# A change to a kernel

A Trainium2 kernel in raw Bass. Each change is traced through the code before it is run; then its result is given, and at the end why.

## The inputs

The reference program's inputs, by name, type and shape:

~~~text
L0_attn_inputs: float32 [32, 256, 128]
L0_attn_Wq: float32 [128, 64]
L0_attn_Wk: float32 [128, 64]
L0_attn_Wg1: float32 [128, 16]
L0_attn_Wg2: float32 [16, 64]
L0_attn_Wv: float32 [128, 128]
L0_attn_Wg: float32 [128, 128]
L0_attn_bg: float32 [128]
L0_attn_Wo: float32 [128, 128]
L0_ffn_router_w: float32 [8, 128]
L0_ffn_w1: float32 [8, 128, 256]
L0_ffn_w2: float32 [8, 256, 128]
~~~

## The kernel

This version passes the check below. Parts that the changes do not touch are left out, as marked.

~~~python
from contextlib import ExitStack
import concourse.bass as bass
from concourse import mybir
ALU = mybir.AluOpType
ACT = mybir.ActivationFunctionType
AX_X = mybir.AxisListType.X
F32 = mybir.dt.float32
F16 = mybir.dt.float16
U32 = mybir.dt.uint32
P = 128
TILES = 4
TOK = TILES * P
HEADS, DK, DV = 16, 4, 8
KW = HEADS * DK
SW = HEADS * DK * DV
EXPERTS = 8
FH = 2
GATE_NORM = 16.0
EPS = 1e-5
# ... lines 20 to 26 stand in the diff
        def sb(name, shape, dt=F32):
            return ctx.enter_context(nc.sbuf_tensor(name, shape, dt))
        def sem(name):
# ... lines 30 to 40 stand in the diff
        w1_hi, w1_lo = sb("w1_hi", [P, EXPERTS, 256], F16), sb("w1_lo", [P, EXPERTS, 256], F16)
        w2_hi, w2_lo = sb("w2_hi", [P, EXPERTS, FH, P], F16), sb("w2_lo", [P, EXPERTS, FH, P], F16)
        wo = sb("wo", [P, P])
        wg1_in, wg2_in, router_in = sb("wg1_in", [P, 16]), sb("wg2_in", [16, KW]), sb("router_in", [EXPERTS, P])
        wg1_t = sb("wg1_t", [16, P])
        vmean = sb("vmean", [P, HEADS])
        bg_row, ones_row, bias = sb("bg_row", [1, P]), sb("ones_row", [1, P]), sb("bias", [P, P])
        ident, tri, first_half = sb("ident", [P, P]), sb("tri", [P, P]), sb("first_half", [P, P])
        second_half, last_row, decay_sum = sb("second_half", [P, P]), sb("last_row", [P, P]), sb("decay_sum", [P, P])
        expert_no = sb("expert_no", [P, TILES, EXPERTS])
        minus_half = sb("minus_half", [P, TILES * HEADS])
# ... lines 52 to 55 left out
        attn = [sb(f"attn{i}", [P, TOK]) for i in range(2)]
        xt_hi = [sb(f"xt_hi{i}", [P, TOK], F16) for i in range(2)]
        xt_lo = [sb(f"xt_lo{i}", [P, TOK], F16) for i in range(2)]
        proj = [sb(f"proj{i}", [P, TILES, CW]) for i in range(2)]
        q_dec, k_dec, carry_dec = sb("q_dec", [P, TILES, KW]), sb("k_dec", [P, TILES, KW]), sb("carry_dec", [P, 2, KW])
        mix = [sb(f"mix{i}", [P, TILES, EXPERTS]) for i in range(2)]
        stats, moments = sb("stats", [P, TILES, 6]), sb("moments", [P, TILES, 2])
        var_eps, rstd = sb("var_eps", [P, TILES]), sb("rstd", [P, TILES])
        xn = sb("xn", [P, TILES, P])
        kg_neg, kg_exp, kg_ln, log_g = (sb(n, [P, TILES, KW]) for n in ("kg_neg", "kg_exp", "kg_ln", "log_g"))
        e_pos, e_neg = sb("e_pos", [P, TILES, KW]), sb("e_neg", [P, TILES, KW])
# ... lines 67 to 70 left out
        kv = [sb(f"kv{i}", [P, SW]) for i in range(4)]
        carry = [sb(f"carry{i}", [P, SW]) for i in range(2)]
        qs = [sb(f"qs{i}", [P, SW]) for i in range(2)]
        o, o_sq = sb("o", [P, TILES, P]), sb("o_sq", [P, TILES, P])
        o_var, o_r = sb("o_var", [P, TILES * HEADS]), sb("o_r", [P, TILES * HEADS])
        o_ve, o_ln = sb("o_ve", [P, TILES * HEADS]), sb("o_ln", [P, TILES * HEADS])
        gate_in, gate_t, gate = (sb(n, [P, TILES, P]) for n in ("gate_in", "gate_t", "gate"))
        o_n, go = sb("o_n", [P, TILES, P]), sb("go", [P, TILES, P])
        go_t = sb("go_t", [P, TOK])
        sil_t, fin1, fin2 = (sb(n, [P, TOK]) for n in ("sil_t", "fin1", "fin2"))
        h_act = [[sb(f"h_act{i}{f}", [P, TOK]) for f in range(FH)] for i in range(2)]
        h_hi = [[sb(f"h_hi{i}{f}", [P, TOK], F16) for f in range(FH)] for i in range(4)]
        h_lo = [[sb(f"h_lo{i}{f}", [P, TOK], F16) for f in range(FH)] for i in range(4)]
        w_small, w_moe, consts, ones_made = sem("w_small"), sem("w_moe"), sem("consts"), sem("ones_made")
        wprep, wprep_pe, split_done = sem("wprep"), sem("wprep_pe"), sem("split_done")
        dve_past = sem("dve_past")
# ... lines 87 to 89 left out
        ln_step, rstd_done, xn_done = sem("ln_step"), sem("rstd_done"), sem("xn_done")
        xt_turned, xt_hi_done, xt_lo_done = sem("xt_turned"), sem("xt_hi_done"), sem("xt_lo_done")
        proj_done, proj_copied = sem("proj_done"), sem("proj_copied")
        router_step, gap_done, gap_t_done, mix_done = sem("router_step"), sem("gap_done"), sem("gap_t_done"), sem("mix_done")
        kg_neg_done, kg_exp_done, kg_ln_done, log_g_done = (
            sem("kg_neg_done"), sem("kg_exp_done"), sem("kg_ln_done"), sem("log_g_done"))
        decay_done, e_done, q_done, k_done = sem("decay_done"), sem("e_done"), sem("q_done"), sem("k_done")
        kv_done, state_done, carry_done = sem("kv_done"), sem("state_done"), sem("carry_done")
        qs_done, o_done, o_sq_done, o_var_done, o_ve_done, o_ln_done, o_r_done = (
            sem("qs_done"), sem("o_done"), sem("o_sq_done"), sem("o_var_done"), sem("o_ve_done"), sem("o_ln_done"),
            sem("o_r_done"))
        gate_in_done, gate_t_done, gate_done, o_n_done, go_done = (
            sem("gate_in_done"), sem("gate_t_done"), sem("gate_done"), sem("o_n_done"), sem("go_done"))
        go_turned, go_t_done, wo_done, attn_done = sem("go_turned"), sem("go_t_done"), sem("wo_done"), sem("attn_done")
        up_done, gelu_done = sem("up_done"), sem("gelu_done")
# ... lines 105 to 110 stand in the diff
        def phases(eng, phase):
            def run(pair, k, least, most):
                def at(d):
# ... lines 114 to 126 stand in the diff
        block = ctx.enter_context(nc.Block())
        @block.sync
        def _(sp):
            sp.dma_start(x_in[0][:, :, :], xb[0]).then_inc(x_loaded[0], 16)
            for dst, src in ((wall[:, CQ:CQ + KW], Wq), (wall[:, CK:CK + KW], Wk), (wall[:, CV:CV + P], Wv),
                             (wall[:, CO:CO + P], Wg), (wg1_in[:, :], Wg1), (wg2_in[:, :], Wg2),
                             (router_in[:, :], router_w), (wo[:, :], Wo),
                             (bg_row[:, :], bg.rearrange("(a n) -> a n", a=1))):
                sp.dma_start(dst, src).then_inc(w_small, 16)
# ... lines 136 to 143 stand in the diff
                    m, mh, mp = at(-1)
                    wait(sp, out_done, m - 1)
                    sp.dma_start(x_res[mp][:, :, :], xb[m]).then_inc(res_loaded[mp], 16)
                if at(-2):
                    b, bh, bp = at(-2)
                    wait(sp, out_done, b + 1)
                    sp.dma_start(ob[b], y_out[bp][:, :, :]).then_inc(stored[bp], 16)
            phases(sp, phase)
            sp.wait_ge(stored[0], 16 * (blocks // 2))
            sp.wait_ge(stored[1], 16 * (blocks // 2))
        @block.gpsimd
        def _(pool):
            pool.memset(ones_row[:, :], 1.0).then_inc(ones_made, 1)
            made = 0
            for m, v in ((ident, 0.0), (tri, 1.0), (first_half, 1.0), (second_half, 1.0), (last_row, 1.0),
                         (carry[0], 0.0), (carry[1], 0.0), (minus_half, -0.5)):
                pool.memset(m[:, :], v).then_inc(consts, 1)
                made += 1
            for e in range(EXPERTS):
# ... lines 163 to 165 left out
            for m, op, base, rows, cols, fill in (
                    (ident, ALU.not_equal, 0, 1, -1, 1.0),
                    (tri, ALU.is_ge, 0, -1, 1, 0.0),
                    (first_half, ALU.is_ge, P // 2 - 1, -1, 0, 0.0),
                    (second_half, ALU.is_ge, -(P // 2), 1, 0, 0.0),
                    (last_row, ALU.is_ge, 1 - P, 1, 0, 0.0)):
                pool.affine_select(out=m[:, :], in_=m[:, :], compare_op=op, fill=fill, base=base,
                                   pattern=[[cols, P]], channel_multiplier=rows).then_inc(consts, 1)
            def outer(b, bp, j):
                if j == 0:
                    wait(pool, k_done, b + 1)
                    wait(pool, state_done, 4 * b)
                kk = k_dec[:, j, :].rearrange("p (h k a) -> p h k a", h=HEADS, a=1).broadcast_to([P, HEADS, DK, DV])
                vv = proj[bp][:, j, CV:CV + P].rearrange("p (h a v) -> p h a v", h=HEADS, a=1).broadcast_to([P, HEADS, DK, DV])
                pool.tensor_tensor(kv[j][:, :].rearrange("p (h k v) -> p h k v", h=HEADS, k=DK), kk, vv,
                                   ALU.mult).then_inc(kv_done, 1)
            def low(b, e):
                h = h_act[e % 2][1]
                wait(pool, down_done, 8 * b + e - 3)
                wait(pool, gelu_done, 16 * b + 2 * e + 2)
                pool.tensor_tensor(h_lo[e % 4][1][:, :], h[:, :], h_hi[e % 4][1][:, :],
# ... lines 187 to 204 stand in the diff
                        wait(pool, added, 8 * m2 + 8)
# ... lines 206 to 214 stand in the diff
                        b, bh, bp = at(0)
                        wait(pool, e_done, 3 * b + 3)
                        wait(pool, qs_done, 4 * b)
                        pool.tensor_tensor(k_dec[:, :, :], proj[bp][:, :, CK:CK + KW], e_neg[:, :, :],
                                           ALU.mult).then_inc(k_done, 1)
                        outer(b, bp, 0)
# ... lines 221 to 227 stand in the diff
            def gelu(b, e):
                for f in range(FH):
# ... lines 230 to 237 stand in the diff
                    wait(act, o_ve_done, m + 1)
                    wait(act, o_r_done, m)
                    act.activation(o_ln[:, :], o_ve[:, :], ACT.Ln).then_inc(o_ln_done, 1)
# ... lines 241 to 243 left out
                    act.activation(kg_exp[:, :, :], kg_neg[:, :, :], ACT.Exp).then_inc(kg_exp_done, 1)
                if b is not None:
# ... lines 246 to 256 stand in the diff
                    wait(act, o_n_done, m)
                    act.activation(o_r[:, :], o_ln[:, :], ACT.Exp, scale=-0.5).then_inc(o_r_done, 1)
                if n is not None:
                    wait(act, kg_exp_done, n + 1)
                    wait(act, log_g_done, n)
                    act.activation(kg_ln[:, :, :], kg_exp[:, :, :], ACT.Ln, bias=1.0).then_inc(kg_ln_done, 1)
# ... lines 263 to 279 stand in the diff
                            wait(act, added, 8 * m + 8)
                            wait(act, fin2_done, m)
                            act.activation(sil_t[:, :], acc[mp][:, :, :].rearrange("p t d -> p (t d)"), ACT.Tanh,
                                           scale=0.5).then_inc(sil_done, 1)
                        if e == 5:
# ... lines 285 to 303 stand in the diff
                                    wait(act, kv_done, 4 * (n - 1))
# ... lines 305 to 312 stand in the diff
                    if e == 6:
                        exponentials(*(at(d)[0] if at(d) else None for d in (-1, 0, 1)))
            phases(act, phase)
        @block.vector
        def _(dve):
            dve.wait_ge(w_small, 16 * 9)
            dve.tensor_reduce(vmean[:, :], wall[:, CV:CV + P].rearrange("p (h v) -> p h v", v=DV), AX_X,
# ... lines 320 to 334 stand in the diff
            dve.tensor_copy(wall_hi[:, :], wall[:, :]).then_inc(wprep, 1)
            dve.wait_ge(wprep, 9)
            dve.tensor_tensor(wall_lo[:, :], wall[:, :], wall_hi[:, :], ALU.subtract).then_inc(split_done, 1)
            def split_moe():
                dve.wait_ge(w_moe, 32)
                dve.tensor_copy(w1_hi[:, :, :], w1_raw[:, :, :]).then_inc(wprep, 1)
                dve.tensor_copy(w2_hi[:, :, :, :], w2_raw[:, :, :, :]).then_inc(wprep, 1)
                dve.wait_ge(wprep, 11)
                dve.tensor_tensor(w1_lo[:, :, :], w1_raw[:, :, :], w1_hi[:, :, :], ALU.subtract).then_inc(split_done, 1)
                dve.tensor_tensor(w2_lo[:, :, :, :], w2_raw[:, :, :, :], w2_hi[:, :, :, :],
                                  ALU.subtract).then_inc(split_done, 1)
            def layer_norm(n, half, par):
                wait(dve, x_loaded[par], 16 * (half + 1))
                wait(dve, ln_step, 3 * n - 1)
                wait(dve, xn_done, n)
                wait(dve, rstd_done, n)
                for j in range(TILES):
                    i = dve.bn_stats(stats[:, j, :], x_in[par][:, j, :])
                i.then_inc(ln_step, 1)
                wait(dve, ln_step, 3 * n + 1)
                dve.sem_inc(dve_past, 1)
                for j in range(TILES):
                    i = dve.bn_aggr(moments[:, j, :], stats[:, j, :])
                i.then_inc(ln_step, 1)
                wait(dve, ln_step, 3 * n + 2)
                dve.tensor_scalar(var_eps[:, :], moments[:, :, 1], EPS, None, ALU.add).then_inc(ln_step, 1)
            def normalise(n, half, par):
                wait(dve, rstd_done, n + 1)
                wait(dve, xt_turned, n)
                for j in range(TILES):
                    i = dve.tensor_scalar(xn[:, j, :], x_in[par][:, j, :], moments[:, j, 0:1], rstd[:, j:j + 1],
                                          ALU.subtract, ALU.mult)
# ... lines 367 to 381 stand in the diff
                wait(dve, router_step, 5 * n + 1)
                dve.tensor_tensor(gap[:, :], top[:, :, 1], top[:, :, 0], ALU.subtract).then_inc(gap_done, 1)
                for j in range(TILES):
                    i = dve.max_index(top_no[:, j, :], top[:, j, :], proj[par][:, j, CR:CR + EXPERTS])
                i.then_inc(router_step, 1)
                wait(dve, router_step, 5 * n + 2)
                dve.tensor_copy(top_nof[:, :, :], top_no[:, :, :]).then_inc(router_step, 1)
                wait(dve, router_step, 5 * n + 3)
# ... lines 390 to 395 stand in the diff
                wait(dve, router_step, 5 * n + 4)
                for pick, pk in ((pick1, p1), (pick2, p2)):
                    i = dve.tensor_tensor(pick[:, :, :], pick[:, :, :],
                                          pk[:, :].rearrange("p (t a) -> p t a", a=1).broadcast_to([P, TILES, EXPERTS]), ALU.mult)
                i.then_inc(router_step, 1)
                wait(dve, router_step, 5 * n + 5)
                wait(dve, added, 8 * (n - 1))
                dve.tensor_tensor(mix[par][:, :, :], pick1[:, :, :], pick2[:, :, :], ALU.add).then_inc(mix_done, 1)
            def log_gate(n, par):
                wait(dve, kg_ln_done, n + 1)
# ... lines 406 to 435 stand in the diff
                wait(dve, o_ln_done, b)
                dve.tensor_reduce(o_var[:, :], o_sq[:, :, :].rearrange("p t (h v) -> p (t h) v", v=DV), AX_X,
# ... lines 438 to 441 left out
            def gate_silu(b):
                wait(dve, gate_t_done, b + 1)
                wait(dve, go_done, b)
                dve.scalar_tensor_tensor(out=gate[:, :, :], in0=gate_t[:, :, :], scalar=1.0, in1=gate_in[:, :, :],
                                         op0=ALU.add, op1=ALU.mult).then_inc(gate_done, 1)
            def gated(b):
                wait(dve, o_r_done, b + 1)
                wait(dve, go_done, b)
                dve.tensor_tensor(o_n[:, :, :].rearrange("p t (h v) -> p (t h) v", v=DV),
                                  o[:, :, :].rearrange("p t (h v) -> p (t h) v", v=DV),
                                  o_r[:, :].rearrange("p (h a) -> p h a", a=1).broadcast_to([P, TILES * HEADS, DV]),
                                  ALU.mult).then_inc(o_n_done, 1)
                wait(dve, o_n_done, b + 1)
                wait(dve, gate_done, b + 1)
                wait(dve, go_turned, b)
                dve.tensor_tensor(go[:, :, :], o_n[:, :, :], gate[:, :, :], ALU.mult).then_inc(go_done, 1)
            def low(b, e):
                wait(dve, down_done, 8 * b + e - 3)
                wait(dve, gelu_done, 16 * b + 2 * e + 1)
                dve.tensor_tensor(h_lo[e % 4][0][:, :], h_act[e % 2][0][:, :], h_hi[e % 4][0][:, :],
                                  ALU.subtract).then_inc(lo_done[0], 1)
            def add_expert(b, bp, e):
                wait(dve, down_done, 8 * b + e + 1)
                if e == 0:
                    wait(dve, mix_done, b + 1)
                    wait(dve, fin1_done, b - 1)
                else:
                    wait(dve, added, 8 * b + e)
                for j in range(TILES):
                    y, w = y_ps[e % 2][:, j * P:(j + 1) * P], mix[bp][:, j, e:e + 1]
                    if e == 0:
                        i = dve.tensor_scalar(acc[bp][:, j, :], y, w, None, ALU.mult)
                    else:
                        i = dve.scalar_tensor_tensor(out=acc[bp][:, j, :], in0=y, scalar=w, in1=acc[bp][:, j, :],
                                                     op0=ALU.mult, op1=ALU.add)
                i.then_inc(added, 1)
            def finish(b, bh, bp):
# ... lines 479 to 484 left out
                wait(dve, res_loaded[bp], 16 * (bh + 1))
                wait(dve, stored[bp], 16 * bh)
                dve.scalar_tensor_tensor(out=y_out[bp][:, :, :].rearrange("p t d -> p (t d)"), in0=fin2[:, :],
                                         scalar=0.5, in1=x_res[bp][:, :, :].rearrange("p t d -> p (t d)"),
# ... lines 489 to 535 stand in the diff
        @block.tensor
        def _(pe):
# ... lines 538 to 548 stand in the diff
                pe.matmul(dst, a_hi, b_lo, start=False, stop=False)
                return pe.matmul(dst, a_lo, b_hi, start=False, stop=stop)
            def up(b, bp, e):
                if e == 0:
                    wait(pe, xt_lo_done, b + 1)
# ... lines 554 to 562 stand in the diff
                wait(pe, lo_done[1], 8 * b + e + 1)
                wait(pe, added, 8 * b + e - 1)
                for j in range(TILES):
                    c = slice(j * P, (j + 1) * P)
                    for f in range(FH):
                        i = three(y_ps[e % 2][:, c], h_hi[e % 4][f][:, c], h_lo[e % 4][f][:, c], w2_hi[:, e, f, :],
                                  w2_lo[:, e, f, :], start=(f == 0), stop=(f == FH - 1))
                i.then_inc(down_done, 1)
# ... lines 571 to 600 stand in the diff
            def phase(at):
                for e in range(EXPERTS):
                    if at(0):
# ... lines 604 to 647 stand in the diff
_OUTS = [((32, 256, 128), 'float32')]
def kernel(**inputs):
# ... lines 650 to 659 left out
    for i, (shape, dtype) in enumerate(_OUTS):
# ... lines 661 to 666 left out
~~~

## The check

Each version is built for the chip and then run in the instruction-level simulator with its race detector on. The run must end, and the outputs must be finite and agree with the reference within bounds. A version can fail by a data race, a semaphore race, a deadlock, NaN or inf, wrong values, a read of memory that it has not written, or a refusal by the build. The simulator fills memory that was never written with NaN and refuses most reads of bytes that still belong to an earlier tile.

## Change 1, to the kernel above

~~~diff
--- before.py
+++ after.py
@@ -20,7 +20,7 @@
 CQ, CK, CG, CR, CV, CO, CW = 0, 64, 128, 192, 200, 328, 456
 def gla_moe_kernel(nc, x, Wq, Wk, Wg1, Wg2, Wv, Wg, bg, Wo, router_w, w1, w2, out):
     blocks = x.shape[0] * x.shape[1] // TOK
-    assert blocks % 2 == 0 and blocks >= 6
+    assert blocks % 2 == 0 and blocks >= 8
     xb = x.rearrange("(n s) (c p) d -> n p (s c) d", s=2, p=P)
     ob = out.rearrange("(n s) (c p) d -> n p (s c) d", s=2, p=P)
     with ExitStack() as ctx:
@@ -30,11 +30,10 @@
             return ctx.enter_context(nc.semaphore(name))
         def ps(name):
             return ctx.enter_context(nc.psum_tensor(name, [P, 512], F32))
-        h_ps = [ps(f"h_ps{i}") for i in range(2)]
+        h_ps = [ps(f"h_ps{i}") for i in range(4)]
         y_ps = [ps(f"y_ps{i}") for i in range(2)]
-        proj_ps = ps("proj_ps")
-        state_ps = [ps(f"state_ps{i}") for i in range(2)]
-        turn_ps = ps("turn_ps")
+        state_ps = ps("state_ps")
+        misc_ps = ps("misc_ps")
         wall = sb("wall", [P, CW])
         wall_hi, wall_lo = sb("wall_hi", [P, CW], F16), sb("wall_lo", [P, CW], F16)
         w1_raw, w2_raw = sb("w1_raw", [P, EXPERTS, 256]), sb("w2_raw", [P, EXPERTS, FH, P])
@@ -105,6 +104,7 @@
         lo_done = [sem(f"lo_done{f}") for f in range(FH)]
         down_done, added = sem("down_done"), sem("added")
         sil_done, fin1_done, fin2_done, out_done = sem("sil_done"), sem("fin1_done"), sem("fin2_done"), sem("out_done")
+        STATE_SLOTS = (0, 2, 4, 5)
         def wait(eng, s, value):
             if not isinstance(value, int) or value > 0:
                 eng.wait_ge(s, value)
@@ -114,13 +114,16 @@
                     i = k + d
                     return (2 * pair + i, pair + i // 2, i % 2) if least <= d <= most else None
                 phase(at)
-            run(0, -1, 1, 1)
-            run(0, 0, 0, 1)
-            run(0, 1, -1, 1)
-            run(0, 2, -2, 1)
-            with eng.Fori(1, blocks // 2 - 1) as pair:
-                run(pair, 1, -2, 1)
-                run(pair, 2, -2, 1)
+            run(0, -2, 2, 2)
+            run(0, -1, 1, 2)
+            run(0, 0, 0, 2)
+            run(0, 1, -1, 2)
+            run(0, 2, -2, 2)
+            with eng.Fori(1, blocks // 2 - 2) as pair:
+                run(pair, 1, -2, 2)
+                run(pair, 2, -2, 2)
+            run(0, blocks - 3, -2, 2)
+            run(0, blocks - 2, -2, 1)
             run(0, blocks - 1, -2, 0)
             run(0, blocks, -2, -1)
             run(0, blocks + 1, -2, -2)
@@ -136,8 +139,8 @@
             sp.dma_start(w1_raw[:, :, :], w1.rearrange("e d f -> d e f")).then_inc(w_moe, 16)
             sp.dma_start(w2_raw[:, :, :, :], w2.rearrange("e (h p) d -> p e h d", p=P)).then_inc(w_moe, 16)
             def phase(at):
-                if at(1) and not (isinstance(at(1)[0], int) and at(1)[0] == 0):
-                    n, half, par = at(1)
+                if at(2) and not (isinstance(at(2)[0], int) and at(2)[0] == 0):
+                    n, half, par = at(2)
                     wait(sp, xn_done, n - 1)
                     sp.dma_start(x_in[par][:, :, :], xb[n]).then_inc(x_loaded[par], 16)
                 if at(-1):
@@ -187,18 +190,17 @@
                                    ALU.subtract).then_inc(lo_done[1], 1)
             def phase(at):
                 for e in range(EXPERTS):
-                    if at(1) and e == 0:
-                        n, half, par = at(1)
+                    if at(2) and e == 4:
+                        n, half, par = at(2)
                         wait(pool, ln_step, 3 * n + 3)
                         wait(pool, xn_done, n)
                         pool.tensor_tensor(rstd[:, :], var_eps[:, :], minus_half[:, 0:TILES],
                                            ALU.pow).then_inc(rstd_done, 1)
-                    if at(-1) and e == 0:
-                        m, mh, mp = at(-1)
-                        outer(m, mp, 1)
-                        outer(m, mp, 3)
                     if at(0):
                         low(at(0)[0], e)
+                    if at(-1) and e < 2:
+                        m, mh, mp = at(-1)
+                        outer(m, mp, 2 + e)
                     if at(-2) and e == 2:
                         m2, _, bp = at(-2)
                         wait(pool, attn_done, m2 + 1)
@@ -206,9 +208,10 @@
                         wait(pool, fin2_done, m2)
                         pool.tensor_tensor(fin1[:, :], acc[bp][:, :, :].rearrange("p t d -> p (t d)"), attn[bp][:, :],
                                            ALU.mult).then_inc(fin1_done, 1)
-                    if at(-1) and e == 1:
-                        wait(pool, gate_done, m)
-                        pool.tensor_tensor(gate_in[:, :, :], proj[mp][:, :, CO:CO + P],
+                    if at(0) and e == 4:
+                        b, bh, bp = at(0)
+                        wait(pool, gate_done, b)
+                        pool.tensor_tensor(gate_in[:, :, :], proj[bp][:, :, CO:CO + P],
                                            bias[:, :].rearrange("p (a n) -> p a n", a=1).broadcast_to([P, TILES, P]),
                                            ALU.add).then_inc(gate_in_done, 1)
                     if at(0) and e == 6:
@@ -221,7 +224,7 @@
                         pool.tensor_tensor(q_dec[:, :, :], proj[bp][:, :, CQ:CQ + KW], e_pos[:, :, :],
                                            ALU.mult).then_inc(q_done, 1)
                     if at(0) and e == 7:
-                        outer(b, bp, 2)
+                        outer(b, bp, 1)
             phases(pool, phase)
         @block.scalar
         def _(act):
@@ -230,8 +233,8 @@
                     wait(act, up_done, 16 * b + 2 * e + f + 1)
                     wait(act, down_done, 8 * b + e - 3)
                     wait(act, lo_done[f], 8 * b + e - 1)
-                    act.activation(h_hi[e % 4][f][:, :], h_ps[f][:, :], ACT.Gelu)
-                    act.activation(h_act[e % 2][f][:, :], h_ps[f][:, :], ACT.Gelu).then_inc(gelu_done, 1)
+                    act.activation(h_hi[e % 4][f][:, :], h_ps[e % 2 * 2 + f][:, :], ACT.Gelu)
+                    act.activation(h_act[e % 2][f][:, :], h_ps[e % 2 * 2 + f][:, :], ACT.Gelu).then_inc(gelu_done, 1)
             def exponentials(m, b, n):
                 act.preload_act_table_set("natural_log_exp_and_others")
                 if m is not None:
@@ -246,11 +249,11 @@
                     wait(act, decay_done, b + 1)
                     wait(act, q_done, b)
                     wait(act, carry_done, 2 * b)
-                    dec = proj_ps[:, 0:TILES * KW].rearrange("p (t k) -> p t k", t=TILES)
+                    dec = misc_ps[:, 0:TILES * KW].rearrange("p (t k) -> p t k", t=TILES)
                     act.activation(e_neg[:, :, :], dec, ACT.Exp, scale=-1.0 / GATE_NORM).then_inc(e_done, 1)
                     act.activation(e_pos[:, :, :], dec, ACT.Exp, scale=1.0 / GATE_NORM).then_inc(e_done, 1)
                     act.activation(carry_dec[:, :, :],
-                                   proj_ps[:, TILES * KW:(TILES + 2) * KW].rearrange("p (s k) -> p s k", s=2),
+                                   misc_ps[:, TILES * KW:(TILES + 2) * KW].rearrange("p (s k) -> p s k", s=2),
                                    ACT.Exp, scale=1.0 / GATE_NORM).then_inc(e_done, 1)
                 if m is not None:
                     wait(act, o_ln_done, m + 1)
@@ -263,17 +266,22 @@
             def phase(at):
                 for e in range(EXPERTS):
                     if at(0):
-                        gelu(at(0)[0], e)
+                        b = at(0)[0]
+                        gelu(b, e)
+                        if e == 5:
+                            wait(act, gate_in_done, b + 1)
+                            wait(act, gate_done, b)
+                            act.activation(gate_t[:, :, :], gate_in[:, :, :], ACT.Tanh, scale=0.5).then_inc(gate_t_done, 1)
                     if at(-2):
                         m2, _, bp = at(-2)
                         if e == 0:
                             wait(act, go_turned, m2 + 1)
                             wait(act, wo_done, m2)
-                            act.activation(go_t[:, :], turn_ps[:, :], ACT.Copy).then_inc(go_t_done, 1)
+                            act.activation(go_t[:, :], misc_ps[:, :], ACT.Copy).then_inc(go_t_done, 1)
                         if e == 1:
                             wait(act, wo_done, m2 + 1)
                             wait(act, fin1_done, m2 - 1)
-                            act.activation(attn[bp][:, :], turn_ps[:, :], ACT.Copy).then_inc(attn_done, 1)
+                            act.activation(attn[bp][:, :], misc_ps[:, :], ACT.Copy).then_inc(attn_done, 1)
                     if at(-1):
                         m, _, mp = at(-1)
                         if e == 3:
@@ -285,19 +293,17 @@
                             wait(act, o_done, 4 * m + 4)
                             wait(act, o_var_done, m)
                             act.activation(o_sq[:, :, :], o[:, :, :], ACT.Square).then_inc(o_sq_done, 1)
-                        if e == 4:
-                            wait(act, gate_in_done, m + 1)
-                            wait(act, gate_done, m)
-                            act.activation(gate_t[:, :, :], gate_in[:, :, :], ACT.Tanh, scale=0.5).then_inc(gate_t_done, 1)
-                    if at(1):
-                        n, half, par = at(1)
-                        if e == 2:
+                    if at(2):
+                        n, half, par = at(2)
+                        if e == 7:
                             wait(act, xt_turned, n + 1)
                             wait(act, up_done, 16 * (n - 1))
                             wait(act, proj_done, 4 * (n - 1))
-                            act.activation(xt_hi[par][:, :], turn_ps[:, :], ACT.Copy).then_inc(xt_hi_done, 1)
-                        if e in (4, 5):
-                            for j in (2 * e - 8, 2 * e - 7):
+                            act.activation(xt_hi[par][:, :], misc_ps[:, :], ACT.Copy).then_inc(xt_hi_done, 1)
+                    if at(1):
+                        n, half, par = at(1)
+                        if e in (2, 3, 4, 5):
+                            for j in (e - 2,):
                                 wait(act, proj_done, 4 * n + j + 1)
                                 if j == 0:
                                     wait(act, gate_in_done, n - 1)
@@ -305,8 +311,8 @@
                                     wait(act, mix_done, n - 1)
                                     wait(act, q_done, n - 1)
                                     wait(act, log_g_done, n - 1)
-                                act.activation(proj[par][:, j, :], proj_ps[:, 0:CW], ACT.Copy).then_inc(proj_copied, 1)
-                        if e == 6:
+                                act.activation(proj[par][:, j, :], misc_ps[:, 0:CW], ACT.Copy).then_inc(proj_copied, 1)
+                        if e == 7:
                             wait(act, gap_done, n + 1)
                             wait(act, router_step, 5 * n - 1)
                             act.activation(gap_t[:, :], gap[:, :], ACT.Tanh, scale=0.5).then_inc(gap_t_done, 1)
@@ -320,15 +326,15 @@
                               ALU.add).then_inc(wprep, 1)
             dve.tensor_scalar(wall[:, CK:CK + KW], wall[:, CK:CK + KW], DK ** -0.5, None, ALU.mult).then_inc(wprep, 1)
             dve.wait_ge(wprep_pe, 1)
-            dve.tensor_copy(wg1_t[:, :], turn_ps[0:16, 0:P]).then_inc(wprep, 1)
-            dve.tensor_copy(wall[:, CR:CR + EXPERTS], turn_ps[:, P:P + EXPERTS]).then_inc(wprep, 1)
-            dve.tensor_copy(bias[:, :], turn_ps[:, 2 * P:3 * P]).then_inc(wprep, 1)
+            dve.tensor_copy(wg1_t[:, :], misc_ps[0:16, 0:P]).then_inc(wprep, 1)
+            dve.tensor_copy(wall[:, CR:CR + EXPERTS], misc_ps[:, P:P + EXPERTS]).then_inc(wprep, 1)
+            dve.tensor_copy(bias[:, :], misc_ps[:, 2 * P:3 * P]).then_inc(wprep, 1)
             dve.wait_ge(wprep, 5)
             vv = wall[:, CV:CV + P].rearrange("p (h v) -> p h v", v=DV)
             dve.scalar_tensor_tensor(out=vv, in0=vmean[:, :].rearrange("p (h a) -> p h a", a=1).broadcast_to([P, HEADS, DV]),
                                      scalar=-1.0 / DV, in1=vv, op0=ALU.mult, op1=ALU.add).then_inc(wprep, 1)
             dve.wait_ge(wprep_pe, 2)
-            dve.tensor_copy(wall[:, CG:CG + KW], proj_ps[:, 0:KW]).then_inc(wprep, 1)
+            dve.tensor_copy(wall[:, CG:CG + KW], misc_ps[:, 3 * P:3 * P + KW]).then_inc(wprep, 1)
             dve.wait_ge(consts, 16 + 5)
             dve.tensor_tensor(decay_sum[:, :], tri[:, :], first_half[:, :], ALU.subtract).then_inc(wprep, 1)
             dve.wait_ge(wprep, 8)
@@ -367,15 +373,17 @@
                 i.then_inc(xn_done, 1)
             def x_low(n, par):
                 wait(dve, xt_hi_done, n + 1)
-                dve.tensor_tensor(xt_lo[par][:, :], turn_ps[:, :], xt_hi[par][:, :], ALU.subtract).then_inc(xt_lo_done, 1)
-            def router(n, par):
+                dve.tensor_tensor(xt_lo[par][:, :], misc_ps[:, :], xt_hi[par][:, :], ALU.subtract).then_inc(xt_lo_done, 1)
+            def negative_abs(n, par):
                 wait(dve, proj_copied, 4 * n + 4)
                 wait(dve, kg_exp_done, n)
-                wait(dve, mix_done, n)
-                wait(dve, gap_t_done, n)
                 kg = proj[par][:, :, CG:CG + KW]
                 dve.scalar_tensor_tensor(out=kg_neg[:, :, :], in0=kg, scalar=-1.0, in1=kg, op0=ALU.mult,
                                          op1=ALU.min).then_inc(kg_neg_done, 1)
+            def router(n, par):
+                wait(dve, mix_done, n)
+                wait(dve, gap_t_done, n)
+                dve.sem_inc(dve_past, 1)
                 for j in range(TILES):
                     i = dve.max(top[:, j, :], proj[par][:, j, CR:CR + EXPERTS])
                 i.then_inc(router_step, 1)
@@ -390,6 +398,7 @@
                 for k, pick in enumerate((pick1, pick2)):
                     i = dve.tensor_tensor(pick[:, :, :], expert_no[:, :, :],
                                           top_nof[:, :, k:k + 1].broadcast_to([P, TILES, EXPERTS]), ALU.is_equal)
+            def mix_weights(n, par):
                 wait(dve, gap_t_done, n + 1)
                 dve.tensor_scalar(p1[:, :], gap_t[:, :], -0.5, 0.5, ALU.mult, ALU.add)
                 dve.tensor_scalar(p2[:, :], gap_t[:, :], 0.5, 0.5, ALU.mult, ALU.add).then_inc(router_step, 1)
@@ -406,30 +415,27 @@
                 wait(dve, decay_done, n)
                 dve.scalar_tensor_tensor(out=log_g[:, :, :], in0=proj[par][:, :, CG:CG + KW], scalar=0.0,
                                          in1=kg_ln[:, :, :], op0=ALU.min, op1=ALU.subtract).then_inc(log_g_done, 1)
-            ORDER = (0, 2, 1, 3)
             def carry_on(b, bp, s):
-                wait(dve, state_done, 4 * b + s + 1)
-                wait(dve, state_done, 4 * (b - 1) + 4)
+                wait(dve, state_done, 4 * b + 2 * s + 1)
+                wait(dve, state_done, 4 * (b - 1) + 2 * s + 2)
                 dd = carry_dec[96:P, s, :].rearrange("p (h k a) -> p h k a", h=HEADS, a=1).broadcast_to([P - 96, HEADS, DK, DV])
                 dve.tensor_tensor(carry[s][96:P, :].rearrange("p (h k v) -> p h k v", h=HEADS, k=DK),
-                                  state_ps[s][96:P, :].rearrange("p (h k v) -> p h k v", h=HEADS, k=DK), dd,
+                                  state_ps[96:P, :].rearrange("p (h k v) -> p h k v", h=HEADS, k=DK), dd,
                                   ALU.mult).then_inc(carry_done, 1)
-            def read_state(b, bp, i):
-                j = ORDER[i]
-                wait(dve, o_done, 4 * b + i - 1)
-                wait(dve, state_done, 4 * b + i + 1)
+            def read_state(b, bp, j):
+                wait(dve, o_done, 4 * b + j - 1)
+                wait(dve, state_done, 4 * b + j + 1)
                 wait(dve, q_done, b + 1)
                 qq = q_dec[:, j, :].rearrange("p (h k a) -> p h k a", h=HEADS, a=1).broadcast_to([P, HEADS, DK, DV])
-                dve.tensor_tensor(qs[i % 2][:, :].rearrange("p (h k v) -> p h k v", h=HEADS, k=DK),
-                                  state_ps[j // 2][:, :].rearrange("p (h k v) -> p h k v", h=HEADS, k=DK), qq,
+                dve.tensor_tensor(qs[j % 2][:, :].rearrange("p (h k v) -> p h k v", h=HEADS, k=DK),
+                                  state_ps[:, :].rearrange("p (h k v) -> p h k v", h=HEADS, k=DK), qq,
                                   ALU.mult).then_inc(qs_done, 1)
-            def sum_keys(b, bp, i):
-                j = ORDER[i]
-                wait(dve, qs_done, 4 * b + i + 1)
-                if i == 0:
+            def sum_keys(b, bp, j):
+                wait(dve, qs_done, 4 * b + j + 1)
+                if j == 0:
                     wait(dve, o_n_done, b)
                 dve.tensor_reduce(o[:, j, :].rearrange("p (h v) -> p h v", h=HEADS),
-                                  qs[i % 2][:, :].rearrange("p (h k v) -> p h v k", h=HEADS, k=DK), AX_X,
+                                  qs[j % 2][:, :].rearrange("p (h k v) -> p h v k", h=HEADS, k=DK), AX_X,
                                   ALU.add).then_inc(o_done, 1)
             def head_var(b):
                 wait(dve, o_sq_done, b + 1)
@@ -489,47 +495,43 @@
                                          op0=ALU.mult, op1=ALU.add).then_inc(out_done, 1)
             def phase(at):
                 for e in range(EXPERTS):
-                    if at(1) and e == 0:
-                        layer_norm(*at(1))
+                    if at(1) and e == 6:
+                        negative_abs(at(1)[0], at(1)[2])
                     if at(0):
                         low(at(0)[0], e)
+                    if at(0) and e >= 4:
+                        add_expert(at(0)[0], at(0)[2], e - 4)
+                    if at(-1) and e < 4:
+                        add_expert(at(-1)[0], at(-1)[2], EXPERTS - 4 + e)
+                    if at(2) and e == 3:
+                        layer_norm(*at(2))
+                    if at(2) and e == 6:
+                        normalise(*at(2))
                     if at(-2) and e == 2:
                         finish(*at(-2))
-                    if at(0) and e >= 3:
-                        add_expert(at(0)[0], at(0)[2], e - 3)
-                    if at(-1) and e < 3:
-                        add_expert(at(-1)[0], at(-1)[2], EXPERTS - 3 + e)
                     if at(1):
                         n, half, par = at(1)
-                        if e == 1:
-                            normalise(n, half, par)
-                        if e == 3:
+                        if e == 0:
                             x_low(n, par)
                         if e == 6:
                             router(n, par)
                         if e == 7:
                             log_gate(n, par)
+                            mix_weights(n, par)
                         if e == 4 and not at(0):
                             split_moe()
                     if at(-1):
                         m, mh, mp = at(-1)
+                        for j, slot in enumerate(STATE_SLOTS):
+                            if e == slot:
+                                if j % 2 == 0:
+                                    carry_on(m, mp, j // 2)
+                                read_state(m, mp, j)
+                                sum_keys(m, mp, j)
                         if e == 1:
-                            carry_on(m, mp, 0)
-                            carry_on(m, mp, 1)
-                            read_state(m, mp, 0)
-                            read_state(m, mp, 1)
-                        if e == 2:
-                            sum_keys(m, mp, 0)
-                            sum_keys(m, mp, 1)
-                        if e == 3:
-                            read_state(m, mp, 2)
-                            read_state(m, mp, 3)
-                        if e == 4:
-                            sum_keys(m, mp, 2)
-                            sum_keys(m, mp, 3)
-                        if e == 5:
+                            gate_silu(m)
+                        if e == 6:
                             head_var(m)
-                            gate_silu(m)
                         if e == 7:
                             gated(m)
             phases(dve, phase)
@@ -538,11 +540,11 @@
             pe.wait_ge(consts, 16 + 5)
             pe.wait_ge(ones_made, 1)
             pe.wait_ge(w_small, 16 * 9)
-            pe.transpose(turn_ps[0:16, 0:P], wg1_in[:, :], ident[:, :])
-            pe.transpose(turn_ps[:, P:P + EXPERTS], router_in[:, :], ident[0:EXPERTS, 0:EXPERTS])
-            pe.matmul(turn_ps[:, 2 * P:3 * P], ones_row[:, :], bg_row[:, :], start=True, stop=True).then_inc(wprep_pe, 1)
+            pe.transpose(misc_ps[0:16, 0:P], wg1_in[:, :], ident[:, :])
+            pe.transpose(misc_ps[:, P:P + EXPERTS], router_in[:, :], ident[0:EXPERTS, 0:EXPERTS])
+            pe.matmul(misc_ps[:, 2 * P:3 * P], ones_row[:, :], bg_row[:, :], start=True, stop=True).then_inc(wprep_pe, 1)
             pe.wait_ge(wprep, 5)
-            pe.matmul(proj_ps[:, 0:KW], wg1_t[:, :], wg2_in[:, :], start=True, stop=True).then_inc(wprep_pe, 1)
+            pe.matmul(misc_ps[:, 3 * P:3 * P + KW], wg1_t[:, :], wg2_in[:, :], start=True, stop=True).then_inc(wprep_pe, 1)
             pe.wait_ge(split_done, 1)
             def three(dst, a_hi, a_lo, b_hi, b_lo, start=True, stop=True):
                 pe.matmul(dst, a_hi, b_hi, start=start, stop=False)
@@ -554,9 +556,9 @@
                     if isinstance(b, int) and b == 0:
                         pe.wait_ge(split_done, 3)
                 for f in range(FH):
-                    wait(pe, gelu_done, 16 * b + 2 * e + f - 1)
+                    wait(pe, gelu_done, 16 * b + 2 * e + f - 3)
                     c = slice(f * P, (f + 1) * P)
-                    three(h_ps[f][:, :], w1_hi[:, e, c], w1_lo[:, e, c], xt_hi[bp][:, :],
+                    three(h_ps[e % 2 * 2 + f][:, :], w1_hi[:, e, c], w1_lo[:, e, c], xt_hi[bp][:, :],
                           xt_lo[bp][:, :]).then_inc(up_done, 1)
             def down(b, e):
                 wait(pe, lo_done[0], 8 * b + e + 1)
@@ -571,30 +573,31 @@
             def project(n, par, j):
                 if j == 0:
                     wait(pe, xt_lo_done, n + 1)
-                    wait(pe, e_done, 3 * (n - 1))
+                    wait(pe, attn_done, n - 2)
                 else:
                     wait(pe, proj_copied, 4 * n + j)
                 c = slice(j * P, (j + 1) * P)
-                three(proj_ps[:, 0:CW], xt_hi[par][:, c], xt_lo[par][:, c], wall_hi[:, :],
+                three(misc_ps[:, 0:CW], xt_hi[par][:, c], xt_lo[par][:, c], wall_hi[:, :],
                       wall_lo[:, :]).then_inc(proj_done, 1)
-            def states(b, i, j):
-                wait(pe, kv_done, 4 * b + i + 1)
-                s = j // 2
-                if i < 2:
-                    wait(pe, qs_done, 4 * (b - 1) + i + 3)
-                    pe.matmul(state_ps[s][:, :], tri[:, :], kv[j][:, :], start=True, stop=True).then_inc(state_done, 1)
+            def states(b, j):
+                wait(pe, kv_done, 4 * b + j + 1)
+                wait(pe, qs_done, 4 * b + j)
+                if j % 2 == 0:
+                    pe.matmul(state_ps[:, :], tri[:, :], kv[j][:, :], start=True, stop=True).then_inc(state_done, 1)
                 else:
-                    wait(pe, qs_done, 4 * b + i - 1)
-                    wait(pe, carry_done, 2 * b + s + 1)
-                    pe.matmul(state_ps[s][:, :], tri[:, :], kv[j][:, :], start=True, stop=False)
-                    pe.matmul(state_ps[s][:, :], last_row[:, :], carry[s][:, :], start=False,
+                    wait(pe, carry_done, 2 * b + j // 2 + 1)
+                    pe.matmul(state_ps[:, :], tri[:, :], kv[j][:, :], start=True, stop=False)
+                    pe.matmul(state_ps[:, :], last_row[:, :], carry[j // 2][:, :], start=False,
                               stop=True).then_inc(state_done, 1)
-            def decay(b, copied):
+            def decay(b, last):
                 wait(pe, log_g_done, b + 1)
-                wait(pe, proj_copied, copied)
-                pe.matmul(proj_ps[:, 0:TILES * KW], decay_sum[:, :],
+                if last:
+                    wait(pe, attn_done, b - 1)
+                else:
+                    wait(pe, proj_copied, 4 * b + 8)
+                pe.matmul(misc_ps[:, 0:TILES * KW], decay_sum[:, :],
                           log_g[:, :, :].rearrange("p t k -> p (t k)"), start=True, stop=True)
-                dst = proj_ps[:, TILES * KW:(TILES + 2) * KW].rearrange("p (s k) -> p s k", s=2)
+                dst = misc_ps[:, TILES * KW:(TILES + 2) * KW].rearrange("p (s k) -> p s k", s=2)
                 pe.matmul(dst, second_half[:, :], log_g[:, 0:TILES:2, :], start=True, stop=False)
                 pe.matmul(dst, first_half[:, :], log_g[:, 1:TILES:2, :], start=False,
                           stop=True).then_inc(decay_done, 1)
@@ -604,44 +607,43 @@
                         b = at(0)[0]
                         up(b, at(0)[2], e)
                         if e == 6:
-                            decay(b, 4 * b + (8 if at(1) else 4))
+                            decay(b, not at(1))
+                    if at(2) and e == 7:
+                        n, half, par = at(2)
+                        wait(pe, xn_done, n + 1)
+                        wait(pe, e_done, 3 * (n - 1))
+                        if isinstance(n, int) and n == 1:
+                            wait(pe, proj_copied, 4)
+                        for j in range(TILES):
+                            i = pe.transpose(misc_ps[:, j * P:(j + 1) * P], xn[:, j, :], ident[:, :])
+                        i.then_inc(xt_turned, 1)
                     if at(-2):
                         m2 = at(-2)[0]
                         if e == 0:
                             wait(pe, go_done, m2 + 1)
-                            wait(pe, xt_lo_done, m2 + (3 if at(0) else 2 if at(-1) else 1))
+                            if at(1):
+                                wait(pe, xt_lo_done, m2 + 4)
+                            elif at(-1):
+                                wait(pe, e_done, 3 * (m2 + 2))
+                            else:
+                                wait(pe, attn_done, m2)
                             for j in range(TILES):
-                                i = pe.transpose(turn_ps[:, j * P:(j + 1) * P], go[:, j, :], ident[:, :])
+                                i = pe.transpose(misc_ps[:, j * P:(j + 1) * P], go[:, j, :], ident[:, :])
                             i.then_inc(go_turned, 1)
                         if e == 1:
                             wait(pe, go_t_done, m2 + 1)
                             for j in range(TILES):
                                 c = slice(j * P, (j + 1) * P)
-                                i = pe.matmul(turn_ps[:, c], go_t[:, c], wo[:, :], start=True, stop=True)
+                                i = pe.matmul(misc_ps[:, c], go_t[:, c], wo[:, :], start=True, stop=True)
                             i.then_inc(wo_done, 1)
-                    if at(1):
-                        n, half, par = at(1)
-                        if e == 2:
-                            wait(pe, xn_done, n + 1)
-                            wait(pe, attn_done, n - 2)
-                            for j in range(TILES):
-                                i = pe.transpose(turn_ps[:, j * P:(j + 1) * P], xn[:, j, :], ident[:, :])
-                            i.then_inc(xt_turned, 1)
-                        if e in (4, 5):
-                            project(n, par, 2 * e - 8)
-                            project(n, par, 2 * e - 7)
-                    if at(0) and e >= 2:
-                        down(b, e - 2)
-                    if at(-1) and e < 2:
-                        down(at(-1)[0], EXPERTS - 2 + e)
-                    if at(-1):
-                        m = at(-1)[0]
-                        if e == 0:
-                            states(m, 0, 0)
-                            states(m, 1, 2)
-                        if e == 2:
-                            states(m, 2, 1)
-                            states(m, 3, 3)
+                    if at(1) and e in (2, 3, 4, 5):
+                        project(at(1)[0], at(1)[2], e - 2)
+                    if at(0) and e >= 3:
+                        down(b, e - 3)
+                    if at(-1) and e < 3:
+                        down(at(-1)[0], EXPERTS - 3 + e)
+                    if at(-1) and e in STATE_SLOTS:
+                        states(at(-1)[0], STATE_SLOTS.index(e))
             phases(pe, phase)
 _INS = ['L0_attn_inputs', 'L0_attn_Wq', 'L0_attn_Wk', 'L0_attn_Wg1', 'L0_attn_Wg2', 'L0_attn_Wv', 'L0_attn_Wg',
         'L0_attn_bg', 'L0_attn_Wo', 'L0_ffn_router_w', 'L0_ffn_w1', 'L0_ffn_w2']
~~~

### Trace

1. Hunks in diff order.
- Header: blocks >= 8.
- PSUM: `h_ps` 2 to 4; `proj_ps`, `turn_ps` and two `state_ps` become `misc_ps` and one `state_ps`.
- `STATE_SLOTS = (0, 2, 4, 5)`.
- `phases`: depth +2, loop to `blocks // 2 - 2`.
- SP: `x_in` loads at distance 2.
- Pool: `rstd` at slot 4, distance 2; `outer` order 0,1,2,3; `gate_in` moves to the current block, slot 4.
- ACT: `gelu` reads `h_ps[e % 2 * 2 + f]`; exponentials and copies use `misc_ps`; `gate_t` at slot 5; `xt_hi` at slot 7, distance 2; one `proj` copy per slot 2..5; `gap_t` at slot 7.
- DVE: preparation reads `misc_ps`; `negative_abs` and `mix_weights` are split from `router`; `x_low` at slot 0; state work in natural order; experts added four slots late.
- PE: new `misc_ps` waits, `states`, `decay`; `down` three slots late.

2. Banks: 4 + 2 + 1 + 1 = 8, each [P, 512] F32 = 2 KiB. That fills PSUM exactly. SBUF allocations do not change.

3. Phase coverage. The printed output has 32*256 = 8192 tokens, so blocks = 16. Prologue k = -2..2; `Fori(1, 6)` gives pairs 1..5 and k = 3..12; then k = 13, 14, 15, 16, 17. At k = 13, `at(2)` is block 15; at k = 14 the maximum is 1, so block 16 is never named. Parity and half come from `i % 2` and `pair + i // 2`, also right for negative i.

4. Does `misc_ps` have one owner at a time in middle phase b? The order is: transposes of b+1 (slot 7 of b-1), `xt_hi` copy, `x_low`, `go` transposes, `go_t` copy, `wo` matmuls, `attn` copy, four projections, decay, exponentials, transposes of b+2.
- `go` transposes: m2 = b-2 and `xt_lo_done, m2 + 4` = b+2, which is `x_low(b+1)`. `x_low` itself waited for `xt_hi_done`.
- `wo` follows `go_t_done`.
- `project(b+1, 0)`: `attn_done, n - 2` = b-1, the count after m2. Each later j waits `proj_copied, 4 * n + j`.
- decay: `proj_copied, 4 * b + 8`, all of b+1.
- transposes of n = b+2: `e_done, 3 * (n - 1)` = 3b+3, all three exponentials.

5. First phases. At k = -2 PE has waited `split_done, 1`, after DVE's reads of preparation data. At k = -1, n = 1, `e_done` is 0 and skipped, but `wait(pe, proj_copied, 4)` covers the projections. At k = 0, n = 2 waits `e_done` 3. At k = 1 there is no `attn` yet; `project(2,0)` needs `xt_lo_done` 3.

6. Last phases. k = 14: `at(1)` exists, so `xt_lo_done` 16 for block 15. k = 15: `e_done, 3 * (m2 + 2)` = 45, block 14; decay(15) takes `attn_done, 14`, which is block 13 copied at slot 1. k = 16: `e_done` 48. k = 17: `attn_done, 15`. Each names the previous user of the bank.

7. Accumulation bits. The second decay group's `start=True` clears bits over the bank, but columns 0:256 receive no further accumulation. The Trainium skill says in PSUM — Partial Sum Buffer that such a clear leaves the data. The preparation matmul at columns 384:448 comes after `wprep, 5`, behind the three copies.

8. `state_ps` is single. `states(m,0)` waits `qs_done, 4m`; j = 1 waits `qs_done` 4m+1 and `carry_done` 2m+1; j = 2 waits 4m+2; j = 3 waits 4m+3 and `carry_done` 2m+2. `carry_on` s = 1 waits `state_done` 4m+3, the matmul of tile 2, and for reuse `4*(b-1)+2s+2` = 4m, the last matmul that read `carry[1]`. Is `carry_dec` ready? `state_done` follows `kv_done`, `k_done`, and Pool's `e_done, 3 * b + 3`. `kv_done` now counts tiles in order 0..3, matching `4 * b + j + 1`.

9. `kv` reuse: `outer(b,0)` at slot 6 waits `state_done, 4 * b`; the last state of b-1 is issued at slot 5. `k_dec` is rewritten after `qs_done, 4 * b`, which lies behind all outer products of b-1.

10. `gate_in` at slot 4 has lost its predecessor wait on `e_done`: can it read `proj[bp]` before the copy? Pool's `low(b,4)` waits `gelu_done`, which needs `up_done`. PE issues `up(b,...)` after decay(b-1) waited `proj_copied, 4b + 4`, or at b = 0 after the explicit wait for 4. The read is ordered. Overwriting waits `gate_in_done, n - 1`, block n-2. `gate_silu(b-1)` at DVE slot 1 gives `gate_done` b before Pool slot 4 and ACT's `gate_t`; no circular wait.

11. `h_ps`: `up(b,e)` waits 16b+2e+f-3, the count of gelu(e-2,f), the same bank. gelu(e) waits `down_done, 8b+e-3`, meaning down(e-4) at PE slot e-1. `down(b,e)` waits `added` 8b+e-1, given by add(e-2) at DVE slot e+2, before PE slot e+3.

12. Is there a cycle in the crowded slots?
- Slot 3: ACT `sil_t` waits `added` 8m+8; DVE add(m,7) waits down(m,7), PE slot 2. Closed.
- Slot 5: ACT `o_sq` waits DVE `sum_keys` 3, which waits PE `states` 3. PE's project 3 before it needs only copy 2, done at ACT slot 4.
- Slot 6: ACT `o_ln` waits DVE `head_var`. DVE before that needs `proj_copied` (ACT slot 5), `rstd_done` (Pool slot 4) and down(b,2) (PE slot 5). `router` no longer waits for current `gap_t`.
- Slot 7: PE transposes need `xn_done` and `e_done` from slot 6; ACT copies `xt_hi`, then `gap_t`; DVE's `mix_weights` follows.
None closes on itself.

13. Router data. `pick1`, `pick2` are rewritten after `mix_done, n`; `gap` after `gap_t_done, n`; `gap_t` after `router_step, 5n - 1`. The split keeps five `router_step` increments per block: max, max_index, copy, p2, multiply. `pick` writes precede p2's increment on the same queue, and the multiply waits 5n+4. The added `sem_inc(dve_past, 1)` only precedes `max`, as one already precedes `bn_aggr`. `mix[par]` waits `added, 8(n-1)`, completed at slot 3.

14. Input side. `x_in[par]` is reloaded after `xn_done, n - 1`, normalise(n-2). `layer_norm` waits `x_loaded` 16(half+1), then `xn_done, n` protects `moments` and `rstd_done, n` protects `var_eps`. `xn` waits `xt_turned, n`. `xt_hi[par]` for b+2 waits `up_done, 16(n-1)` = 16(b+1), all of b's reads, and `proj_done`.

15. `acc`: add(b,0) at slot 4 waits `fin1_done, b - 1`; ACT's earlier `sil_t` read precedes the current gelus on which `down_done` depends. Lines inside `finish` and around `kg_exp` are left out; no verdict rests on them.

16. Forecast: no fault emerges. The riskiest new access is the `go` transpose into `misc_ps` at slot 0, while the previous phase's normalised input may still be there; `wait(pe, xt_lo_done, m2 + 4)` closes it, with `e_done` and `attn_done` variants in the tail. The version should pass, with residual risk in unseen lines.

Verdict before the run: it passes the check (chance of passing: 84 in 100).

### Result

The version passed the check.

## Why change 1 passed

A near version deadlocked:

~~~text
DeadlockException: Deadlock detected!
simulate(): machine quiescent with 14 timeline(s) still parked — deadlock:
  Core 0: ACT waits for PL, PL waits for ACT.
  The program has branches, so an instruction said to be still to come may never run.
  Core 0: ACT is stuck at I-775 (EventSemaphore, just before kernel.py:312): gate_in_done (Sem144) is 0 and must be >= 1. PL I-223 (TensorTensor, kernel.py:213) would add 1, but comes 1 instruction after I-222, where PL is stuck; 7 more instructions would add to it.
[cut]
~~~

From that version to this one:

~~~diff
--- before.py
+++ after.py
@@ -209,7 +209,8 @@
                         pool.tensor_tensor(fin1[:, :], acc[bp][:, :, :].rearrange("p t d -> p (t d)"), attn[bp][:, :],
                                            ALU.mult).then_inc(fin1_done, 1)
-                    if at(-1) and e == 3:
-                        wait(pool, gate_done, m)
-                        pool.tensor_tensor(gate_in[:, :, :], proj[mp][:, :, CO:CO + P],
+                    if at(0) and e == 4:
+                        b, bh, bp = at(0)
+                        wait(pool, gate_done, b)
+                        pool.tensor_tensor(gate_in[:, :, :], proj[bp][:, :, CO:CO + P],
                                            bias[:, :].rearrange("p (a n) -> p a n", a=1).broadcast_to([P, TILES, P]),
                                            ALU.add).then_inc(gate_in_done, 1)
@@ -266,5 +267,10 @@
                 for e in range(EXPERTS):
                     if at(0):
-                        gelu(at(0)[0], e)
+                        b = at(0)[0]
+                        gelu(b, e)
+                        if e == 5:
+                            wait(act, gate_in_done, b + 1)
+                            wait(act, gate_done, b)
+                            act.activation(gate_t[:, :, :], gate_in[:, :, :], ACT.Tanh, scale=0.5).then_inc(gate_t_done, 1)
                     if at(-2):
                         m2, _, bp = at(-2)
@@ -288,8 +294,4 @@
                             wait(act, o_var_done, m)
                             act.activation(o_sq[:, :, :], o[:, :, :], ACT.Square).then_inc(o_sq_done, 1)
-                        if e == 4:
-                            wait(act, gate_in_done, m + 1)
-                            wait(act, gate_done, m)
-                            act.activation(gate_t[:, :, :], gate_in[:, :, :], ACT.Tanh, scale=0.5).then_inc(gate_t_done, 1)
                     if at(2):
                         n, half, par = at(2)
@@ -527,7 +529,8 @@
                                 read_state(m, mp, j)
                                 sum_keys(m, mp, j)
+                        if e == 1:
+                            gate_silu(m)
                         if e == 6:
                             head_var(m)
-                            gate_silu(m)
                         if e == 7:
                             gated(m)
~~~

Easiest break: the `gate_in` buffer's place in Pool's queue. At k = 1, slot 2, ACT's copy into `proj` for n = 2, j = 0 waits `gate_in_done, n - 1`, that is 1, because `proj[0]` still holds block 0's gate input. ACT issues the gelus of slot 3 only after it.

In the near version Pool built block 0's `gate_in` at k = 1, slot 3, behind `low(1, 3)`, which waits `gelu_done, 16 * b + 2 * e + 2` = 24, given by ACT's slot-3 gelu. ACT needed Pool's slot 3 and Pool needed ACT's slot 3. The message fits: ACT wants `gate_in_done` at 1, and I-223 would add it but stands behind I-222, where PL is stuck. The message does not name what I-222 waits for; `low(1, 3)` is likely.

Here `if at(0) and e == 4:` builds it at k = 0, behind `low(0, 4)`, whose gelu ACT has issued without that wait. ACT's `gate_t` follows at slot 5, after gelu 4. The early slot then needs `gate_done, b` by slot 4, so `gate_silu(m)` stands at DVE slot 1. Left at slot 6 it would follow `low(b, 6)`, which needs a gelu of slot 6, behind ACT's slot-5 wait (not run). The deciding rule comes from the code: an in-order queue must not wait for work queued behind its own later increments.

On a chip. No chip run of this version is shown, and a pass in the simulator leaves that open.

The trace in hindsight. The forecast was right. Steps 10 and 12 decided it. Step 10 placed `gate_in` after the copy into `proj`, and `gate_silu` at DVE slot 1 ahead of Pool slot 4. Step 12 walked slots 3, 5, 6 and 7, but not slot 2, where ACT's copy waits `gate_in_done, n - 1`. Step 10 quoted that wait only as protection against overwriting and did not ask which Pool slot supplies it; nor did step 12 follow ACT's slot-5 wait back to Pool slot 4. So "None closes on itself" rested on an incomplete walk. The pass settles the doubt of step 15 about the left-out lines in `finish` and around `kg_exp` for the simulator only.

To carry over. When pipeline work moves between phases or slots, take every wait on its semaphore, including those that guard buffer reuse, and check that the increment does not stand behind something the waiting queue issues only after that wait.
